# A change to a kernel

A Trainium2 kernel in raw Bass. Each change is traced through the code before it is run; then its result is given, and at the end why.

## The inputs

From the reference program:

~~~python
kernel_name = 'mk_xattn_ffn_d1_seqx_r8_74f95d'
~~~

The reference program's inputs, by name, type and shape:

~~~text
x: float32 [4, 256, 256]
itok_BxS_13_99985: int32 [4, 256]
ctx_2048: float32 [4, 256, 256]
L0_ffn_router_w: float32 [16, 256]
L0_ffn_e_bias: float32 [16]
L0_ffn_gate_up_proj: float32 [16, 192, 256]
L0_ffn_down_proj: float32 [16, 256, 96]
L0_ffn_shared_gate_w: float32 [96, 256]
L0_ffn_shared_up_w: float32 [96, 256]
L0_ffn_shared_down_w: float32 [256, 96]
~~~

## The kernel

This version passes the check below. Parts that the changes do not touch are left out, as marked.

~~~python
from contextlib import ExitStack
import concourse.bass as bass
from concourse import mybir
F32 = mybir.dt.float32
F32R = mybir.dt.float32r
I32 = mybir.dt.int32
U8 = mybir.dt.uint8
BF16 = mybir.dt.bfloat16
ALU = mybir.AluOpType
ACT = mybir.ActivationFunctionType
AX = mybir.AxisListType
P = 128
TOKENS = 1024
D = 256
KC = D // P
HALF = 512
HALVES = TOKENS // HALF
TT = HALF // P
E1 = 4
VOCAB = 12500
PER_EXPERT = VOCAB // E1
EPS = 1e-5
E2 = 16
TOP = 4
I = 96
CH = E2 * I // P
ITEMS = CH + 1
RW = I
SHK = P + I
# ... lines 30 to 36 stand in the diff
STAGE = 1024
SLOTS = 4
# ... lines 39 to 52 stand in the diff
        def sem(name):
            return ctx.enter_context(nc.semaphore(name))
        x = sb("x", [P, HALVES * TT, D])
        xt = sb("xt", [P, KC, TOKENS])
        stage = sb("stage", [P, SLOTS, STAGE])
        ctx_hi = sb("ctx_hi", [P, E1, KC, D], F32R)
        ctx_lo = sb("ctx_lo", [P, E1, KC, D], F32R)
        gu_hi = sb("gu_hi", [P, GU], F32R)
        gu_lo = sb("gu_lo", [P, GU], F32R)
        wd_hi = sb("wd_hi", [P, ITEMS, D], F32R)
        wd_lo = sb("wd_lo", [P, ITEMS, D], F32R)
        consts_sb = sb("consts_sb", [P, P + E2 + GROUPS])
        pick_rows = sb("pick_rows", [P, GROUPS, GROUP], F32R)
        warm = sb("warm", [P, HALF], BF16)
# ... lines 67 to 75 stand in the diff
        xn_lo = sb("xn_lo", [P, HALVES, KC, HALF], F32R)
        act_sb = sb("act_sb", [P, 2, HALF])
        prod = sb("prod", [P, 2, HALF])
        hid = sb("hid", [P, 2, HALF])
# ... lines 80 to 82 left out
        bias = sb("bias", [P, E2])
# ... lines 84 to 89 left out
        wsume = sb("wsume", [P, TT])
        winv = sb("winv", [P, TT])
        comb = sb("comb", [P, TT, E2])
        comb_parts = sb("comb_parts", [P, TT, 2 * E2], F32R)
# ... lines 94 to 100 stand in the diff
        ids_in, xt_in, bias_in, consts_in = sem("ids_in"), sem("xt_in"), sem("bias_in"), sem("consts_in")
        out_written = sem("out_written")
        w_hi, w_lo = sem("w_hi"), sem("w_lo")
# ... lines 104 to 110 stand in the diff
        h1_high = sem("h1_high")
        z_picked = sem("z_picked")
        x1_done = sem("x1_done")
        rw_done, logits_done, scored, combined, combt_done = sem("rw_done"), sem("logits_done"), sem("scored"), sem("combined"), sem("combt_done")
        gate_done, up_done, silu_done, prod_done = sem("gate_done"), sem("up_done"), sem("silu_done"), sem("prod_done")
        hid_done, hhi_done, hlo_done, down_done = sem("hid_done"), sem("hhi_done"), sem("hlo_done"), sem("down_done")
        acc_done, out_ready = sem("acc_done"), sem("out_ready")
        early = 8
        items = [(0, c) for c in range(early + 1)] + [(1, 0)]
        items += [(0, c) for c in range(early + 1, ITEMS)] + [(1, c) for c in range(1, ITEMS)]
# ... lines 121 to 130 stand in the diff
            if g == place[1, 0] - 2:
                side_order += [("n2", 1, 0, 4), ("n2", 1, 1, 5)]
            if g == place[1, 0] + 1:
                side_order += [("router", 1, 0, 5)]
            if g == place[1, 1] - 1:
                side_order += [("combt", 1, 0, 5)]
        side_at = {u[:3]: n for n, u in enumerate(side_order)}
        def wait_side_read(eng, b, n):
            before = [u for u in side_order[:n] if u[3] == b]
            if not before:
                return
            what, h, k, _ = before[-1]
            if what in ("n1", "n2"):
# ... lines 144 to 151 stand in the diff
                eng.wait_ge(prod_done, routed(place[h, k]))
            elif what == "router":
# ... lines 154 to 159 stand in the diff
            return I if c == 0 else P
        def gu_cols(c, k, up):
            if c == 0:
                at = k * SHK + up * P
                return slice(at, at + I)
            at = SH + (c - 1) * CW + (k * 2 + up) * P
            return slice(at, at + P)
        def outs(h):
            last = h == HALVES - 1
# ... lines 169 to 178 stand in the diff
            eng.wait_ge(h1_done if layer == 1 else x1_done, h * KC + m + 1)
        downs = [place[h, c] for h in range(HALVES) for c in range(ITEMS)]
        downs_at = {g: [g] for g in range(N)}
        downs_at[place[1, 0]] = []
# ... lines 183 to 186 left out
        def routed(g):
            return sum(c > 0 for _, c in items[:g + 1])
        def wait_down(eng, g):
            h, c = items[g]
            if c == ITEMS - 1:
                eng.wait_ge(acc_done, (h + 1) * KC)
# ... lines 193 to 201 stand in the diff
            if what == "ctx":
                e = at // (KC * D)
                st = st.rearrange("p (k f) -> p k f", k=KC)
                return ctx_d[:, e], st, ctx_hi[:, e], ctx_lo[:, e]
            if what == "gu":
                return gu_d[:, at:at + cols], st, gu_hi[:, at:at + cols], gu_lo[:, at:at + cols]
            if what == "wd0":
                st = stage[0:I, n % SLOTS, 0:cols]
                return wd0_d, st, wd_hi[0:I, 0], wd_lo[0:I, 0]
# ... lines 211 to 216 stand in the diff
            def load_piece(n):
                if n >= SLOTS:
                    sp.wait_ge(w_hi, n - SLOTS + 1)
                    sp.wait_ge(w_lo, n - SLOTS + 1)
                dram, st, _, _ = piece_aps(n)
                sp.dma_start(st, dram).then_inc(slot_in[n % SLOTS], 16)
            sp.dma_start(x[:, 0:TT // 2], x_d[:, 0:TT // 2]).then_inc(x_in[0], 16)
            sp.dma_start(x[:, TT // 2:TT], x_d[:, TT // 2:TT]).then_inc(x_in[1], 16)
            load_piece(0)
            sp.dma_start(consts_sb[:], consts_d).then_inc(consts_in, 16)
            for n in range(1, SLOTS):
# ... lines 228 to 238 stand in the diff
                    s = slice(h * HALF + t.start, h * HALF + t.stop)
                    sp.dma_start(out_d[:, k, s], xt[:, k, s]).then_inc(out_written, 16)
            for h in range(HALVES):
                write_output(h)
            sp.wait_ge(out_written, 16 * sum(len(outs(h)) for h in range(HALVES)))
        @block.gpsimd
        def _(pool):
            nc.gpsimd.memset(warm[:], 0.0).then_inc(warm_set, 1)
            nc.gpsimd.memset(power[:], -0.5).then_inc(consts, 1)
            nc.gpsimd.memset(biased[:, :, E2:], SENTINEL).then_inc(consts, 1)
            pool.wait_ge(consts, 2)
            def low_part(n):
# ... lines 251 to 275 stand in the diff
                act.wait_ge(slot_in[n % SLOTS], 16 * (n // SLOTS + 1))
                _, st, hi, _ = piece_aps(n)
                nc.scalar.activation(hi, st, ACT.Copy).then_inc(w_hi, 1)
            def x_high(what, h, k):
                act.wait_ge(side_done, side_at[what, h, k] + 1)
                if what == "n2":
                    act.wait_ge(z_done, (mixed[1, h, KC - 1] + 1) * E1)
                nc.scalar.activation(xn_hi[:, h, k], side_bank(what, h, k)[:], ACT.Copy).then_inc(xhi_done, 1)
            def first_z(n):
# ... lines 285 to 308 stand in the diff
                    nc.scalar.activation(x[:, at:at + TT // KC].rearrange("p t d -> p (t d)"),
                                         side_bank("x1", h, pair)[:], ACT.Copy).then_inc(x1_copied, 1)
            def router_logits(h):
                act.wait_ge(gate_done, place[h, 0] + 1)
                if h:
                    act.wait_ge(side_done, side_at["router", h - 1, 0] + 1)
                nc.scalar.activation(logits[RW:, :], gate_bank(place[h, 0])[RW:, :], ACT.Copy).then_inc(logits_done, 1)
            def silu_gate(g):
# ... lines 317 to 320 left out
                else:
                    act.wait_ge(h1_done, HALVES * KC)
                nc.scalar.activation(act_sb[0:w, g % 2], gate_bank(g)[0:w, :], ACT.Silu).then_inc(silu_done, 1)
            def hid_high(g):
                w = widths(items[g][1])
                act.wait_ge(hid_done, g + 1)
                if g in former:
                    wait_down(act, former[g])
                elif g < RING:
# ... lines 330 to 374 stand in the diff
                    x_high("n2", 1, 1)
                if g == place[1, 0] + 2:
                    score(1)
                if g == place[1, 0]:
                    router_logits(1)
                silu_gate(g)
                if g == 1:
# ... lines 382 to 387 stand in the diff
        @block.vector
        def _(dve):
            steps = [0]
            def step(ins):
# ... lines 392 to 423 stand in the diff
                dve.wait_ge(side_done, side_at[what, h, k] + 1)
                nc.vector.tensor_tensor(xn_lo[:, h, k], side_bank(what, h, k)[:], xn_hi[:, h, k].bitcast(F32),
                                        ALU.subtract).then_inc(xlo_done, 1)
            def thresholds(h, experts=range(1, E1)):
                dve.wait_ge(ids_in, 16)
                for e in experts:
                    last = step(nc.vector.tensor_scalar(beyond[:, e - 1, h * HALF:(h + 1) * HALF],
                                                        ids[:, h * HALF:(h + 1) * HALF],
                                                        float(e * PER_EXPERT), None, ALU.is_ge))
                return last
            def pick(n, masked, experts=range(1, E1)):
                h = mixes[n][1]
                dve.wait_ge(z_first, n + 1)
                dve.wait_ge(dstep, masked)
                for e in experts:
                    dve.wait_ge(z_done, n * E1 + e + 1)
# ... lines 440 to 446 stand in the diff
                dve.wait_ge(z_silu, b + 1)
                last = step(nc.vector.tensor_tensor(hid[:, b % 2], act_sb[:, n % 2], prod[:, n % 2], ALU.mult))
                dve.wait_ge(dstep, last)
                nc.vector.tensor_scalar(h_hi[:, b], hid[:, b % 2], 1.0, None, ALU.mult).then_inc(h1_high, 1)
                dve.wait_ge(h1_high, b + 1)
                nc.vector.tensor_tensor(h_lo[:, b], hid[:, b % 2], h_hi[:, b].bitcast(F32),
                                        ALU.subtract).then_inc(h1_done, 1)
            def add_block_1(n):
                _, h, m = mixes[n]
                dve.wait_ge(xt_in, 16)
                dve.wait_ge(z_picked, (n + 1) * (E1 - 1))
                o = xt[:, m, h * HALF:(h + 1) * HALF]
                nc.vector.tensor_tensor(o, prod[:, n % 2], o, ALU.add).then_inc(x1_done, 1)
            def router_low_rows():
                n = gu_piece(0)
                dve.wait_ge(w_hi, n + 1)
                dve.wait_ge(w_lo, n + 1)
                hi, lo = (w[:, 0:SH].rearrange("p (k c) -> p k c", k=KC) for w in (gu_hi, gu_lo))
                nc.vector.tensor_copy(hi[:, :, RW + E2:RW + 2 * E2], lo[:, :, RW:RW + E2].bitcast(F32)).then_inc(rw_done, 1)
            def mark_best(h):
                dve.wait_ge(scored, h + 1)
                dve.wait_ge(consts, 2)
                dve.wait_ge(bias_in, 16)
                last = step(nc.vector.tensor_tensor(
                    biased[:, :, 0:E2], scores[:], bias[:].unsqueeze(1).to_broadcast([P, TT, E2]), ALU.add))
                dve.wait_ge(dstep, last)
                for t in range(TT):
                    last = step(nc.vector.max(best[:, t], biased[:, t, 0:E2]))
                dve.wait_ge(dstep, last)
                last = step(nc.vector.memset(best[:, :, TOP:], SENTINEL))
                dve.wait_ge(dstep, last)
                for t in range(TT):
                    last = step(nc.vector.match_replace(marked[:, t], best[:, t], biased[:, t], MARK))
                return last
            def normalise_scores(h, marks):
# ... lines 482 to 484 left out
                last = step(nc.vector.scalar_tensor_tensor(out=weight[:], in0=marked[:, :, 0:E2], scalar=MARK, in1=scores[:],
# ... lines 486 to 489 left out
                last = step(nc.vector.tensor_scalar(wsume[:], wsum[:], 1e-20, None, ALU.add))
                dve.wait_ge(dstep, last)
                last = step(nc.vector.reciprocal(winv[:], wsume[:]))
                dve.wait_ge(dstep, last)
                last = step(nc.vector.tensor_tensor(comb[:], weight[:], winv[:].unsqueeze(2).to_broadcast([P, TT, E2]), ALU.mult))
                dve.wait_ge(dstep, last)
                high, low = comb_parts[:, :, 0:E2], comb_parts[:, :, E2:]
                last = step(nc.vector.tensor_copy(high, comb[:]))
# ... lines 498 to 506 left out
                nc.vector.tensor_tensor(prod[:, g % 2], act_sb[:, g % 2], side_bank("spread", *items[g])[:], ALU.mult).then_inc(prod_done, 1)
            def hidden_2(g):
# ... lines 509 to 517 left out
                nc.vector.tensor_tensor(hid[0:w, g % 2], src, up_bank(g)[0:w, :], ALU.mult).then_inc(hid_done, 1)
            def hid_low(g):
                w = widths(items[g][1])
                dve.wait_ge(hhi_done, g + 1)
                nc.vector.tensor_tensor(h_lo[0:w, slot[g]], hid[0:w, g % 2], h_hi[0:w, slot[g]].bitcast(F32),
                                        ALU.subtract).then_inc(hlo_done, 1)
            def output(h):
                for n, (k, t) in enumerate(outs(h)):
                    dve.wait_ge(acc_done, h * KC + k + 1)
                    o = xt[:, k, h * HALF + t.start:h * HALF + t.stop]
                    nc.vector.tensor_tensor(o, acc[k][:, t], o, ALU.add).then_inc(out_ready, 1)
            for n, tiles in enumerate((range(TT // 2), range(TT // 2, TT))):
# ... lines 530 to 536 stand in the diff
            x_low("n1", 0, 1)
# ... lines 538 to 578 stand in the diff
                    x_low("n2", 1, 0)
                    x_low("n2", 1, 1)
                product(g)
# ... lines 582 to 584 left out
                if g == place[1, 1] + 1:
                    output(0)
                hid_low(g)
# ... lines 588 to 594 stand in the diff
                    normalise_scores(1, marks)
            output(1)
        @block.tensor
        def _(pe):
            def side_wait(what, h, c):
                u = side_at[what, h, c]
                b = side_order[u][3]
                wait_side_read(pe, b, u)
                return bank[b]
# ... lines 604 to 610 stand in the diff
                        if t == TT - 1:
# ... lines 612 to 625 stand in the diff
                    parts = [(xn_hi[:, h, k], xn_lo[:, h, k]) for k in range(KC)]
                else:
                    parts = [(h_hi[:, h * KC + k], h_lo[:, h * KC + k]) for k in range(KC)]
                def operands(k, low):
                    if layer == 1:
# ... lines 631 to 681 stand in the diff
                for t in range(TT):
                    ins = nc.tensor.matmul(b[:, t * E2:(t + 1) * E2], logits[RW:, t * P:(t + 1) * P],
                                           consts_sb[RW:, P:P + E2], start=True, stop=True)
                ins.then_inc(side_done, 1)
            def combine_transposes(h):
                pe.wait_ge(combined, h + 1)
                b = side_wait("combt", h, 0)
                for t in range(TT):
                    ins = nc.tensor.transpose(b[0:2 * E2, t * P:(t + 1) * P], comb_parts[:, t].bitcast(F32), consts_sb[:, 0:P])
                ins.then_inc(side_done, 1)
            def spread_weights(g):
                h, c = items[g]
                pe.wait_ge(pick_rows_set, 1)
                pe.wait_ge(combt_done, h + 1)
                b = side_wait("spread", h, c)
                rows = pick_rows[:, (c - 1) * P // GROUP:c * P // GROUP].rearrange("p g r -> p (g r)")
                nc.tensor.matmul(b[:], rows, combt[:, h], start=True, stop=True).then_inc(side_done, 1)
            def gate_or_up(g, up):
                h, c = items[g]
                w = widths(c)
                if h == 0:
                    n = gu_piece(c)
                    pe.wait_ge(w_hi, n + 1)
# ... lines 705 to 720 stand in the diff
                out = (up_bank if up else gate_bank)(g)
                for k in range(KC):
                    cols = gu_cols(c, k, up)
# ... lines 724 to 731 stand in the diff
                    ins = nc.tensor.matmul(out[0:rows, :], gu_hi[:, wide], xn_lo[:, h, k], start=False, stop=(k == KC - 1))
                ins.then_inc(up_done if up else gate_done, 1)
            def down(g, outputs=range(KC)):
                h, c = items[g]
                w = widths(c)
                if h == 0:
                    n = wd_piece(c)
# ... lines 739 to 745 stand in the diff
                for k in outputs:
                    cols = slice(k * P, (k + 1) * P)
                    pe.wait_ge(hhi_done, g + 1)
                    nc.tensor.matmul(acc[k][:], wd_lo[0:w, c, cols], hi, start=(c == 0), stop=False)
                    nc.tensor.matmul(acc[k][:], wd_hi[0:w, c, cols], hi, start=False, stop=False)
                    pe.wait_ge(hlo_done, g + 1)
                    ins = nc.tensor.matmul(acc[k][:], wd_hi[0:w, c, cols], lo, start=False, stop=(c == ITEMS - 1))
                    if c == ITEMS - 1:
                        ins.then_inc(acc_done, 1)
                if c < ITEMS - 1 and KC - 1 in outputs:
                    ins.then_inc(down_done, 1)
            pe.wait_ge(warm_set, 1)
            for _ in range(WARM_UP):
                nc.tensor.matmul(bank[7][:], warm[:, 0:P], warm[:], start=True, stop=True)
# ... lines 760 to 780 stand in the diff
                    x1_transposes(1, 1)
                if g == place[1, 0] - 2:
                    norm_transposes("n2", 3, 1)
                if g == place[1, 0] + 1:
                    router(1)
# ... lines 786 to 793 left out
def kernel(**inputs):
# ... lines 795 to 799 left out
    gate = gup[:, :I, :].reshape(E2 * I, D)
    up = gup[:, I:, :].reshape(E2 * I, D)
    def feature_major(*mats):
        return np.stack([m.T.reshape(KC, P, m.shape[0]).transpose(1, 0, 2) for m in mats], axis=2)
    router = a["L0_ffn_router_w"]
# ... lines 805 to 808 left out
    for part in range(2):
# ... lines 810 to 829 left out
~~~

## The check

Each version is built for the chip and then run in the instruction-level simulator with its race detector on. The run must end, and the outputs must be finite and agree with the reference within bounds. A version can fail by a data race, a semaphore race, a deadlock, NaN or inf, wrong values, a read of memory that it has not written, or a refusal by the build. The simulator fills memory that was never written with NaN and refuses most reads of bytes that still belong to an earlier tile.

## Change 1, to the kernel above

~~~diff
--- before.py
+++ after.py
@@ -30,7 +30,7 @@
 SH = KC * SHK
 CW = 2 * KC * P
 GU = SH + CH * CW
-WARM_UP = 12
+WARM_UP = 20
 LAG = 2
 SENTINEL = -3.0e38
 MARK = 3.0e38
@@ -39,14 +39,19 @@
 GROUP = 32
 GROUPS = E2 * I // GROUP
 RING = HALVES * KC
+NORMS = 2 * HALVES
+BY_VECTOR = (0, 2)
 def weight_pieces():
     pieces = [("ctx", e * KC * D, KC * D) for e in range(E1)]
-    pieces += [("gu", 0, SH)] + [("gu", c, STAGE) for c in range(SH, GU, STAGE)]
-    pieces += [("wd0", 0, D)] + [("wd", c, STAGE) for c in range(0, CH * D, STAGE)]
+    pieces += [("gu", 0, SH), ("gu", SH, STAGE), ("wd0", 0, D)]
+    for c in range(0, CH, STAGE // D):
+        pieces += [("wd", c * D, STAGE)]
+        pieces += [("gu", SH + at * CW, STAGE) for at in range(c + 2, min(c + 6, CH), STAGE // CW)]
     return pieces
 def build(nc, x_d, xt_d, ids_d, ctx_d, bias_d, gu_d, wd0_d, wd_d, consts_d, out_d):
     pieces = weight_pieces()
-    last_piece = {what: n for n, (what, _, _) in enumerate(pieces)}
+    piece_at = {(what, at): n for n, (what, at, _) in enumerate(pieces)}
+    early_pieces = 9
     with ExitStack() as ctx:
         def sb(name, shape, dt=F32):
             return ctx.enter_context(nc.sbuf_tensor(name, shape, dt))
@@ -67,9 +72,10 @@
         ids = sb("ids", [P, TOKENS], I32)
         beyond = sb("beyond", [P, E1 - 1, TOKENS], U8)
         stats = sb("stats", [P, TT, 6])
-        meanvar = sb("meanvar", [P, TT, 2])
-        vareps = sb("vareps", [P, TT])
-        rstd = sb("rstd", [P, TT])
+        meanvar = sb("meanvar", [P, NORMS, TT, 2])
+        vareps = sb("vareps", [P, NORMS, TT])
+        rstd = sb("rstd", [P, NORMS, TT])
+        shift = sb("shift", [P, NORMS, TT])
         power = sb("power", [P, TT])
         xn = sb("xn", [P, TT, D])
         xn_hi = sb("xn_hi", [P, HALVES, KC, HALF], F32R)
@@ -94,7 +100,7 @@
         combt = sb("combt", [P, HALVES, HALF], F32R)
         bank = [ctx.enter_context(nc.psum_tensor(f"bank{n}", [P, HALF], F32)) for n in range(8)]
         work = bank[0:4]
-        side = bank[4:6]
+        first_ring = bank[0:4] + bank[6:8]
         acc = bank[6:8]
         x_in = [sem(f"x_in{n}") for n in range(3)]
         slot_in = [sem(f"slot_in{s}") for s in range(SLOTS)]
@@ -104,7 +110,9 @@
         consts, warm_set = sem("consts"), sem("warm_set")
         combt_zero, pick_rows_set, x1_copied = sem("combt_zero"), sem("pick_rows_set"), sem("x1_copied")
         dstep = sem("dstep")
-        varied, powered, normed = sem("varied"), sem("powered"), sem("normed")
+        varied, powered, shifted = sem("varied"), sem("powered"), sem("shifted")
+        normed_v, normed_a = sem("normed_v"), sem("normed_a")
+        x1_turned = sem("x1_turned")
         side_done = sem("side_done")
         xhi_done, xlo_done = sem("xhi_done"), sem("xlo_done")
         z_done, z_first, z_silu, h1_done = sem("z_done"), sem("z_first"), sem("z_silu"), sem("h1_done")
@@ -121,10 +129,11 @@
         N = len(items)
         place = {item: g for g, item in enumerate(items)}
         side_order = [("n1", 0, 0, 4), ("n1", 0, 1, 5), ("n1", 1, 0, 4), ("n1", 1, 1, 5),
-                      ("x1", 0, 0, 6), ("x1", 0, 1, 7), ("n2", 0, 0, 4), ("n2", 0, 1, 5),
-                      ("router", 0, 0, 5), ("combt", 0, 0, 5)]
+                      ("n2", 0, 0, 4), ("n2", 0, 1, 5), ("router", 0, 0, 5), ("combt", 0, 0, 5)]
         for g in range(1, N):
-            if items[g][1] > 0:
+            if g == 2:
+                side_order += [("spread", *items[1], 5)]
+            if g > 1 and items[g][1] > 0:
                 side_order += [("spread", *items[g], 4 + g % 2)]
             if g == 2:
                 side_order += [("x1", 1, 0, 4), ("x1", 1, 1, 5)]
@@ -144,8 +153,6 @@
                 count = (HALVES * KC if what == "n2" else 0) + h * KC + k + 1
                 eng.wait_ge(xhi_done, count)
                 eng.wait_ge(xlo_done, count)
-            elif what == "x1" and h == 0:
-                eng.wait_ge(normed, TT * (HALVES + h + 1))
             elif what == "x1":
                 eng.wait_ge(x1_copied, k + 1)
             elif what == "spread":
@@ -154,6 +161,24 @@
                 eng.wait_ge(scored, h + 1)
             else:
                 eng.wait_ge(combt_done, h + 1)
+        ring_order = [("z", n, e) for n in range(6) for e in range(E1)]
+        ring_order += [("z", 6, 0), ("z", 6, 1), ("x1", 0, 0), ("x1", 0, 1), ("z", 6, 2), ("z", 6, 3)]
+        ring_order += [("z", 7, 0), ("z", 7, 1), ("gate", 0, 0), ("up", 0, 0), ("z", 7, 2), ("z", 7, 3)]
+        ring_at = {u: n for n, u in enumerate(ring_order)}
+        def ring_bank(what, n, e):
+            return first_ring[ring_at[what, n, e] % len(first_ring)]
+        def wait_ring_read(eng, what, n, e):
+            at = ring_at[what, n, e] - len(first_ring)
+            if at < 0:
+                return
+            what, n, e = ring_order[at]
+            if what == "z" and e == 0:
+                eng.wait_ge(z_first, n + 1)
+            elif what == "z":
+                eng.wait_ge(z_picked, n * (E1 - 1) + e)
+            elif what == "x1":
+                eng.wait_ge(normed_v, (HALVES + 1) * len(BY_VECTOR))
+                eng.wait_ge(normed_a, (HALVES + 1) * (TT - len(BY_VECTOR)))
         def side_bank(what, h, c):
             return bank[side_order[side_at[what, h, c]][3]]
         def widths(c):
@@ -169,10 +194,10 @@
             parts = [2 if last and k == KC - 1 else 1 for k in range(KC)]
             return [(k, slice(n * HALF // parts[k], (n + 1) * HALF // parts[k])) for k in range(KC) for n in range(parts[k])]
         def gu_piece(c):
-            return last_piece["ctx"] + 1 + (0 if c == 0 else 1 + (c - 1) * CW // STAGE)
+            return piece_at["gu", 0 if c == 0 else SH + (c - 1) * CW // STAGE * STAGE]
         def wd_piece(c):
-            return last_piece["wd0"] + (0 if c == 0 else 1 + (c - 1) * D // STAGE)
-        mixes = [(1, 0, 0), (1, 0, 1), (1, 1, 0), (2, 0, 0), (2, 0, 1), (1, 1, 1), (2, 1, 0), (2, 1, 1)]
+            return piece_at["wd0", 0] if c == 0 else piece_at["wd", (c - 1) * D // STAGE * STAGE]
+        mixes = [(layer, h, m) for layer in (1, 2) for h in range(HALVES) for m in range(KC)]
         mixed = {mix: n for n, mix in enumerate(mixes)}
         def wait_mixed(eng, n):
             layer, h, m = mixes[n]
@@ -193,9 +218,9 @@
             else:
                 eng.wait_ge(down_done, downs.index(g) + 1 - h)
         def gate_bank(g):
-            return acc[0] if g == 0 else work[2 * ((g + 1) % 2)]
+            return work[2 * ((g + 1) % 2)]
         def up_bank(g):
-            return acc[1] if g == 0 else work[2 * ((g + 1) % 2) + 1]
+            return work[2 * ((g + 1) % 2) + 1]
         def piece_aps(n):
             what, at, cols = pieces[n]
             st = stage[:, n % SLOTS, 0:cols]
@@ -211,6 +236,16 @@
             hi = wd_hi[:, 1:, :].rearrange("p c d -> p (c d)")[:, at:at + cols]
             lo = wd_lo[:, 1:, :].rearrange("p c d -> p (c d)")[:, at:at + cols]
             return wd_d[:, at:at + cols], st, hi, lo
+        def tile_to_norm(n, t):
+            if n != HALVES:
+                return x[:, n % HALVES * TT + t]
+            at = t % (TT // KC) * D
+            return ring_bank("x1", 0, t // (TT // KC))[:, at:at + D]
+        def wait_normed(eng, n, t):
+            if t in BY_VECTOR:
+                eng.wait_ge(normed_v, n * len(BY_VECTOR) + BY_VECTOR.index(t) + 1)
+            else:
+                eng.wait_ge(normed_a, n * (TT - len(BY_VECTOR)) + t // 2 + 1)
         block = ctx.enter_context(nc.Block())
         @block.sync
         def _(sp):
@@ -228,11 +263,10 @@
                 load_piece(n)
             sp.dma_start(x[:, TT:], x_d[:, TT:]).then_inc(x_in[2], 16)
             sp.dma_start(ids[:], ids_d.partition_broadcast(P)).then_inc(ids_in, 16)
+            sp.dma_start(xt[:], xt_d).then_inc(xt_in, 16)
+            sp.dma_start(bias[:], bias_d.partition_broadcast(P)).then_inc(bias_in, 16)
             for n in range(SLOTS, len(pieces)):
                 load_piece(n)
-                if n == 6:
-                    sp.dma_start(xt[:], xt_d).then_inc(xt_in, 16)
-                    sp.dma_start(bias[:], bias_d.partition_broadcast(P)).then_inc(bias_in, 16)
             def write_output(h):
                 for n, (k, t) in enumerate(outs(h)):
                     sp.wait_ge(out_ready, h * KC + n + 1)
@@ -251,25 +285,32 @@
                 pool.wait_ge(w_hi, n + 1)
                 pool.wait_ge(slot_in[n % SLOTS], 16 * (n // SLOTS + 1))
                 _, st, hi, lo = piece_aps(n)
-                nc.gpsimd.tensor_tensor(lo, st, hi.bitcast(F32), ALU.subtract).then_inc(w_lo, 1)
-            def rstd_of(n, cols=slice(0, TT)):
-                pool.wait_ge(varied, n + 1)
-                if n >= 2:
-                    pool.wait_ge(normed, TT * (n - 1))
-                nc.gpsimd.tensor_tensor(rstd[:, cols], vareps[:, cols], power[:, cols], ALU.pow).then_inc(powered, 1)
+                if pieces[n][2] < STAGE:
+                    nc.gpsimd.tensor_tensor(lo, st, hi.bitcast(F32), ALU.subtract).then_inc(w_lo, 1)
+                    return
+                for part in range(2):
+                    s = slice(part * STAGE // 2, (part + 1) * STAGE // 2)
+                    ins = nc.gpsimd.tensor_tensor(lo[:, s], st[:, s], hi[:, s].bitcast(F32), ALU.subtract)
+                ins.then_inc(w_lo, 1)
+            def rstd_of(n, count, cols=slice(0, TT)):
+                pool.wait_ge(varied, count)
+                nc.gpsimd.tensor_tensor(rstd[:, n, cols], vareps[:, n, cols], power[:, cols], ALU.pow).then_inc(powered, 1)
             nc.gpsimd.memset(combt[:].bitcast(F32), 0.0).then_inc(combt_zero, 1)
-            rstd_of(0, slice(0, TT // 2))
-            rstd_of(1, slice(TT // 2, TT))
+            rstd_of(0, 1, slice(0, TT // 2))
+            rstd_of(0, 2, slice(TT // 2, TT))
             for n in range(E1):
                 low_part(n)
-            rstd_of(2)
-            for n in range(E1, len(pieces)):
-                if n == last_piece["wd"] - 1:
-                    rstd_of(3)
-                low_part(n)
+            rstd_of(1, 3)
             pool.wait_ge(consts_in, 16)
             nc.gpsimd.tensor_copy(pick_rows[:], consts_sb[:, P + E2:].unsqueeze(2).to_broadcast([P, GROUPS, GROUP])).then_inc(pick_rows_set, 1)
-            rstd_of(4)
+            for n in range(E1, early_pieces):
+                low_part(n)
+            rstd_of(2, 4)
+            low_part(early_pieces)
+            low_part(early_pieces + 1)
+            rstd_of(3, 5)
+            for n in range(early_pieces + 2, len(pieces)):
+                low_part(n)
         @block.scalar
         def _(act):
             def high_part(n):
@@ -285,24 +326,35 @@
                 act.wait_ge(z_done, n * E1 + 1)
                 if n >= 2:
                     wait_mixed(act, n - 2)
-                nc.scalar.activation(prod[:, n % 2], work[0][:], ACT.Copy).then_inc(z_first, 1)
+                nc.scalar.activation(prod[:, n % 2], ring_bank("z", n, 0)[:], ACT.Copy).then_inc(z_first, 1)
+            def apply_norm(n, tiles=range(TT)):
+                act.wait_ge(shifted, n + 2 if n > 0 or tiles[0] > 0 else 1)
+                if n > 0:
+                    what, hh = [("n1", 0), ("n1", 1), ("n2", 0)][n - 1]
+                    act.wait_ge(side_done, side_at[what, hh, 1] + 1)
+                for t in tiles:
+                    if t not in BY_VECTOR:
+                        nc.scalar.activation(xn[:, t], tile_to_norm(n, t), ACT.Identity, bias=shift[:, n, t:t + 1],
+                                             scale=rstd[:, n, t:t + 1]).then_inc(normed_a, 1)
             def silu_z(n):
                 act.wait_ge(z_picked, (n + 1) * (E1 - 1))
                 if n >= 2:
-                    wait_mixed(act, max(k for k in range(n) if mixes[k][0] == 1 and k % 2 == n % 2))
+                    wait_mixed(act, n - 2)
                 nc.scalar.activation(act_sb[:, n % 2], prod[:, n % 2], ACT.Silu).then_inc(z_silu, 1)
             def score(h):
+                nc.scalar.preload_act_table(ACT.Sigmoid)
                 act.wait_ge(side_done, side_at["router", h, 0] + 1)
                 if h:
                     act.wait_ge(combined, h)
                 nc.scalar.activation(scores[:].rearrange("p t e -> p (t e)"),
                                      side_bank("router", h, 0)[:, 0:TT * E2], ACT.Sigmoid).then_inc(scored, 1)
+                nc.scalar.preload_act_table(ACT.Silu)
             def combine_rows(h):
                 act.wait_ge(combt_zero, 1)
                 act.wait_ge(side_done, side_at["combt", h, 0] + 1)
                 nc.scalar.activation(combt[0:2 * E2, h], side_bank("combt", h, 0)[0:2 * E2, :], ACT.Copy).then_inc(combt_done, 1)
             def copy_x1(h):
-                act.wait_ge(normed, HALVES * TT)
+                act.wait_ge(normed_v, HALVES * len(BY_VECTOR))
                 for pair in range(KC):
                     act.wait_ge(side_done, side_at["x1", h, pair] + 1)
                     at = h * TT + pair * (TT // KC)
@@ -330,45 +382,42 @@
                     act.wait_ge(z_done, (mixed[2, g // KC, KC - 1] + 1) * E1)
                 nc.scalar.activation(h_hi[0:w, slot[g]], hid[0:w, g % 2], ACT.Copy).then_inc(hhi_done, 1)
             nc.scalar.preload_act_table(ACT.Silu)
+            apply_norm(0, range(TT // 2))
             high_part(0)
+            apply_norm(0, range(TT // 2, TT))
             high_part(1)
-            high_part(2)
             x_high("n1", 0, 0)
             x_high("n1", 0, 1)
+            high_part(2)
             high_part(3)
             first_z(0)
+            apply_norm(1)
+            silu_z(0)
+            first_z(1)
             x_high("n1", 1, 0)
             x_high("n1", 1, 1)
-            high_part(4)
-            silu_z(0)
-            high_part(5)
-            first_z(1)
-            high_part(6)
             silu_z(1)
             first_z(2)
-            high_part(7)
-            high_part(8)
+            high_part(4)
             silu_z(2)
             first_z(3)
-            high_part(9)
-            high_part(10)
+            high_part(5)
+            silu_z(3)
             first_z(4)
-            high_part(11)
-            high_part(12)
-            high_part(13)
+            high_part(6)
+            high_part(7)
             first_z(5)
-            high_part(14)
-            silu_z(5)
-            for n in range(15, len(pieces)):
-                high_part(n)
+            high_part(8)
+            first_z(6)
+            apply_norm(2)
+            first_z(7)
             x_high("n2", 0, 0)
             x_high("n2", 0, 1)
-            first_z(6)
             router_logits(0)
             silu_gate(0)
             score(0)
             hid_high(0)
-            first_z(7)
+            late_pieces = {1: 9, 2: 10, 3: 11, 5: 12, 6: 13, 7: 14}
             for g in range(1, N):
                 if g == place[1, 0] - 1:
                     x_high("n2", 1, 0)
@@ -382,6 +431,10 @@
                     combine_rows(0)
                 if g == 2:
                     copy_x1(1)
+                if g in late_pieces:
+                    high_part(late_pieces[g])
+                if g == 5:
+                    apply_norm(3)
                 if g == place[1, 1] - 1:
                     combine_rows(1)
                 hid_high(g)
@@ -392,32 +445,31 @@
                 steps[0] += 1
                 ins.then_inc(dstep, 1)
                 return steps[0]
-            def tile_to_norm(n, t):
-                if n != HALVES:
-                    return x[:, n % HALVES * TT + t]
-                at = t % (TT // KC) * D
-                return side_bank("x1", n - HALVES, t // (TT // KC))[:, at:at + D]
             def tile_stats(n, t):
                 if n > HALVES:
                     dve.wait_ge(x1_copied, t // (TT // KC) + 1)
                 elif n == HALVES:
-                    dve.wait_ge(side_done, side_at["x1", n - HALVES, t // (TT // KC)] + 1)
+                    dve.wait_ge(x1_turned, t // (TT // KC) + 1)
                 step(nc.vector.bn_stats(stats[:, t], tile_to_norm(n, t)))
-            def layer_norm_vars(tiles=range(TT)):
+            def layer_norm_vars(n, tiles=range(TT)):
                 dve.wait_ge(dstep, steps[0])
                 for t in tiles:
-                    step(nc.vector.bn_aggr(meanvar[:, t], stats[:, t]))
+                    step(nc.vector.bn_aggr(meanvar[:, n, t], stats[:, t]))
                 dve.wait_ge(dstep, steps[0])
                 s = slice(tiles[0], tiles[-1] + 1)
-                nc.vector.tensor_scalar(vareps[:, s], meanvar[:, s, 1], EPS, None, ALU.add).then_inc(varied, 1)
+                nc.vector.tensor_scalar(vareps[:, n, s], meanvar[:, n, s, 1], EPS, None, ALU.add).then_inc(varied, 1)
             def layer_norm_apply(n, tiles=range(TT)):
                 dve.wait_ge(powered, n + 2 if n > 0 or tiles[0] > 0 else 1)
+                s = slice(tiles[0], tiles[-1] + 1)
+                nc.vector.scalar_tensor_tensor(out=shift[:, n, s], in0=meanvar[:, n, s, 0], scalar=-1.0, in1=rstd[:, n, s],
+                                               op0=ALU.mult, op1=ALU.mult).then_inc(shifted, 1)
                 if n > 0:
                     what, hh = [("n1", 0), ("n1", 1), ("n2", 0)][n - 1]
                     dve.wait_ge(side_done, side_at[what, hh, 1] + 1)
                 for t in tiles:
-                    nc.vector.tensor_scalar(xn[:, t], tile_to_norm(n, t), meanvar[:, t, 0:1], rstd[:, t:t + 1],
-                                            ALU.subtract, ALU.mult).then_inc(normed, 1)
+                    if t in BY_VECTOR:
+                        nc.vector.tensor_scalar(xn[:, t], tile_to_norm(n, t), meanvar[:, n, t, 0:1], rstd[:, n, t:t + 1],
+                                                ALU.subtract, ALU.mult).then_inc(normed_v, 1)
             def x_low(what, h, k):
                 n = (HALVES * KC if what == "n2" else 0) + h * KC + k
                 dve.wait_ge(xhi_done, n + 1)
@@ -440,7 +492,7 @@
                     if e > 1:
                         dve.wait_ge(z_picked, n * (E1 - 1) + e - 1)
                     nc.vector.copy_predicated(prod[:, n % 2], beyond[:, e - 1, h * HALF:(h + 1) * HALF],
-                                              work[e][:]).then_inc(z_picked, 1)
+                                              ring_bank("z", n, e)[:]).then_inc(z_picked, 1)
             def hidden_1(n):
                 _, h, m = mixes[n]
                 b = h * KC + m
@@ -530,7 +582,7 @@
                 dve.wait_ge(x_in[n], 16)
                 for t in tiles:
                     tile_stats(0, t)
-                layer_norm_vars(tiles)
+                layer_norm_vars(0, tiles)
             for n, tiles in enumerate((range(TT // 2), range(TT // 2, TT))):
                 layer_norm_apply(0, tiles)
             x_low("n1", 0, 0)
@@ -538,41 +590,43 @@
             dve.wait_ge(x_in[2], 16)
             for t in range(TT):
                 tile_stats(1, t)
-            layer_norm_vars()
+            layer_norm_vars(1)
             masked = [thresholds(0)]
+            pick(0, masked[0], [1])
             layer_norm_apply(1)
-            pick(0, masked[0])
+            pick(0, masked[0], [2, 3])
+            hidden_1(0)
             x_low("n1", 1, 0)
             x_low("n1", 1, 1)
-            hidden_1(0)
-            for e in range(1, E1):
-                pick(1, masked[0], [e])
-                last = thresholds(1, [e])
-            masked.append(last)
+            pick(1, masked[0])
+            masked.append(thresholds(1))
             hidden_1(1)
             pick(2, masked[1])
             hidden_1(2)
-            router_low_rows()
-            for n in (3, 4):
+            pick(3, masked[1])
+            hidden_1(3)
+            for n in (4, 5):
                 pick(n, masked[0])
                 add_block_1(n)
-            pick(5, masked[1], [1])
+                if n == 4:
+                    router_low_rows()
+            pick(6, masked[1], [1])
             for t in range(TT):
                 tile_stats(2, t)
-            layer_norm_vars()
-            pick(5, masked[1], [2, 3])
+            layer_norm_vars(2)
+            pick(6, masked[1], [2])
             layer_norm_apply(2)
-            hidden_1(5)
+            pick(6, masked[1], [3])
+            add_block_1(6)
             x_low("n2", 0, 0)
             x_low("n2", 0, 1)
-            pick(6, masked[1])
-            add_block_1(6)
+            pick(7, masked[1], [1])
             hidden_2(0)
             hid_low(0)
+            pick(7, masked[1], [2])
             marks = mark_best(0)
-            pick(7, masked[1], [1])
             normalise_scores(0, marks)
-            pick(7, masked[1], [2, 3])
+            pick(7, masked[1], [3])
             add_block_1(7)
             for g in range(1, N):
                 if g == place[1, 0] - 1:
@@ -588,7 +642,7 @@
                 if g == 4:
                     for t in range(TT):
                         tile_stats(3, t)
-                    layer_norm_vars()
+                    layer_norm_vars(3)
                 if g == 5:
                     layer_norm_apply(3)
                 if g == place[1, 0] + 2:
@@ -604,7 +658,7 @@
             def norm_transposes(what, n, h):
                 banks = [side_wait(what, h, k) for k in range(KC)]
                 for t in range(TT):
-                    pe.wait_ge(normed, TT * n + t + 1)
+                    wait_normed(pe, n, t)
                     for k in range(KC):
                         ins = nc.tensor.transpose(banks[k][:, t * P:(t + 1) * P], xn[:, t, k * P:(k + 1) * P],
                                                   consts_sb[:, 0:P])
@@ -612,14 +666,18 @@
                             ins.then_inc(side_done, 1)
             def x1_transposes(h, pair):
                 pe.wait_ge(x1_done, (h + 1) * KC)
-                b = side_wait("x1", h, pair)
+                if h == 0:
+                    wait_ring_read(pe, "x1", 0, pair)
+                    b = ring_bank("x1", 0, pair)
+                else:
+                    b = side_wait("x1", h, pair)
                 for t in range(TT // KC):
                     at = h * HALF + (pair * (TT // KC) + t) * P
                     for k in range(KC):
                         ins = nc.tensor.transpose(b[:, t * D + k * P:t * D + (k + 1) * P], xt[:, k, at:at + P],
                                                   consts_sb[:, 0:P])
-                ins.then_inc(side_done, 1)
-            def mix(n, between=lambda: None, after=0, late=False):
+                ins.then_inc(x1_turned if h == 0 else side_done, 1)
+            def mix(n, between={}):
                 layer, h, m = mixes[n]
                 f = slice(m * P, (m + 1) * P)
                 if layer == 1:
@@ -631,51 +689,26 @@
                         pe.wait_ge(xlo_done if low else xhi_done, h * KC + k + 1)
                     else:
                         pe.wait_ge(h1_done if low else h1_high, h * KC + k + 1)
-                def bank_read(e):
-                    if n > 0 and e == 0:
-                        pe.wait_ge(z_first, n)
-                    elif n > 0:
-                        pe.wait_ge(z_picked, (n - 1) * (E1 - 1) + e)
                 def term(e, k, a, b, start=False, stop=False):
-                    return nc.tensor.matmul(work[e][:], (ctx_hi, ctx_lo)[a][:, e, k, f], parts[k][b], start=start, stop=stop)
-                if layer == 2 and m == 0:
-                    for e in range(E1):
-                        if e == 0:
-                            operands(0, False)
-                        bank_read(e)
-                        term(e, 0, 1, 0, start=True)
-                        term(e, 0, 0, 0)
-                        if e == 0:
-                            operands(0, True)
-                        term(e, 0, 0, 1)
-                    between()
-                    operands(1, False)
-                    groups = [range(E1)] if late else [[e] for e in range(E1)]
-                    for group in groups:
-                        for e in group:
-                            term(e, 1, 1, 0)
-                            term(e, 1, 0, 0)
-                        if group[0] == 0:
-                            operands(1, True)
-                        for e in group:
-                            term(e, 1, 0, 1, stop=True).then_inc(z_done, 1)
-                    return
+                    return nc.tensor.matmul(ring_bank("z", n, e)[:], (ctx_hi, ctx_lo)[a][:, e, k, f], parts[k][b],
+                                            start=start, stop=stop)
                 for e in range(E1):
                     if n == 0:
                         pe.wait_ge(w_hi, e + 1)
-                        pe.wait_ge(w_lo, e + 1)
-                    bank_read(e)
+                    wait_ring_read(pe, "z", n, e)
                     for k in range(KC):
                         if e == 0:
                             operands(k, False)
-                        term(e, k, 1, 0, start=(k == 0))
-                        term(e, k, 0, 0)
+                        term(e, k, 0, 0, start=(k == 0))
+                        if n == 0 and k == 0:
+                            pe.wait_ge(w_lo, e + 1)
+                        term(e, k, 1, 0)
                         if e == 0:
                             operands(k, True)
                         ins = term(e, k, 0, 1, stop=(k == KC - 1))
                     ins.then_inc(z_done, 1)
-                    if e == after:
-                        between()
+                    if e in between:
+                        between[e]()
             def router(h):
                 pe.wait_ge(logits_done, h + 1)
                 b = side_wait("router", h, 0)
@@ -705,16 +738,15 @@
                     pe.wait_ge(w_lo, n + 1)
                 if c == 0:
                     pe.wait_ge(rw_done, 1)
-                    pe.wait_ge(xhi_done, (HALVES + h + 1) * KC)
-                    pe.wait_ge(xlo_done, (HALVES + h + 1) * KC)
-                if g == 1 and not up:
+                if g == 0:
+                    wait_ring_read(pe, "up" if up else "gate", 0, 0)
+                elif g == 1 and not up:
                     pe.wait_ge(z_first, len(mixes))
-                    pe.wait_ge(z_picked, len(mixes) * (E1 - 1) - 2)
-                elif g == 2 and not up:
-                    pe.wait_ge(z_picked, len(mixes) * (E1 - 1))
-                elif g > 2 and up:
+                elif g == 1:
+                    pe.wait_ge(z_picked, (len(mixes) - 1) * (E1 - 1) + 1)
+                elif up:
                     pe.wait_ge(hid_done, g - 1)
-                elif g > 2:
+                else:
                     pe.wait_ge(silu_done, g - 1)
                     if items[g - 2][1] == 0:
                         pe.wait_ge(logits_done, items[g - 2][0] + 1)
@@ -724,8 +756,10 @@
                     wide = slice(cols.start, cols.start + P) if c == 0 and not up else cols
                     rows = wide.stop - wide.start
                     if c == 0:
+                        pe.wait_ge(xhi_done, (HALVES + h) * KC + k + 1)
                         nc.tensor.matmul(out[0:rows, :], gu_hi[:, wide], xn_hi[:, h, k], start=(k == 0), stop=False)
                         nc.tensor.matmul(out[0:w, :], gu_lo[:, cols], xn_hi[:, h, k], start=False, stop=False)
+                        pe.wait_ge(xlo_done, (HALVES + h) * KC + k + 1)
                     else:
                         nc.tensor.matmul(out[:], gu_lo[:, cols], xn_hi[:, h, k], start=(k == 0), stop=False)
                         nc.tensor.matmul(out[:], gu_hi[:, cols], xn_hi[:, h, k], start=False, stop=False)
@@ -739,7 +773,7 @@
                     pe.wait_ge(w_hi, n + 1)
                     pe.wait_ge(w_lo, n + 1)
                 if g == 0:
-                    pe.wait_ge(logits_done, 1)
+                    pe.wait_ge(z_picked, len(mixes) * (E1 - 1))
                 elif c == 0:
                     pe.wait_ge(out_ready, h * KC)
                 hi, lo = h_hi[0:w, slot[g]], h_lo[0:w, slot[g]]
@@ -760,21 +794,20 @@
             pe.wait_ge(consts_in, 16)
             norm_transposes("n1", 0, 0)
             mix(0)
-            mix(1, lambda: norm_transposes("n1", 1, 1))
-            for n in range(2, 5):
+            mix(1, {1: lambda: norm_transposes("n1", 1, 1)})
+            for n in range(2, 6):
                 mix(n)
-            mix(5, lambda: (x1_transposes(0, 0), x1_transposes(0, 1)), 1)
-            mix(6, lambda: norm_transposes("n2", 2, 0), late=True)
-            gate_or_up(0, False)
-            gate_or_up(0, True)
-            router(0)
-            mix(7)
+            mix(6, {1: lambda: (x1_transposes(0, 0), x1_transposes(0, 1))})
+            mix(7, {0: lambda: norm_transposes("n2", 2, 0),
+                    1: lambda: (gate_or_up(0, False), gate_or_up(0, True), router(0))})
             for g in range(1, N):
                 gate_or_up(g, False)
+                if g == 2:
+                    spread_weights(1)
+                gate_or_up(g, True)
                 if g == 1:
                     combine_transposes(0)
-                gate_or_up(g, True)
-                if items[g][1] > 0:
+                elif items[g][1] > 0:
                     spread_weights(g)
                 if g == 2:
                     x1_transposes(1, 0)
~~~

### Trace

1. Hunks in order.
   - `WARM_UP` goes from 12 to 20 (bank 7).
   - `weight_pieces` is reordered and `piece_at` replaces `last_piece`.
   - `meanvar`, `vareps` and `rstd` become per norm, and `shift` is new.
   - `first_ring` is banks 0-3, 6, 7.
   - `normed` splits into `normed_v` and `normed_a`; `shifted` and `x1_turned` are new.
   - `side_order` loses x1 of half 0 and moves spread 1.
   - `ring_order`, `ring_bank` and `wait_ring_read` are new.
   - `mixes` is reordered, and item 0 uses `work[2]` and `work[3]`.
   - The DMA of `xt` and `bias` moves earlier.
   - Pool splits 1024-wide low parts and places `rstd_of` anew.
   - ACT gains `apply_norm` and `late_pieces`.
   - DVE and PE orders follow.

2. Pieces. ctx is 0-3, gu0 is 4, gu(SH) is 5, wd0 is 6, and wd at 0 is 7. The gu pieces at 2 and 4 are 8 and 9. Then wd at 1024 is 10, gu at 6 and 8 are 11 and 12, wd at 2048 is 13, and gu at 10 is 14. That makes 15 pieces. `gu_piece(5)` asks for SH+2048, which is piece 9; `wd_piece(9)` asks for 2048, which is piece 13. Every key exists. ACT issues 0-8 before the loop and 9-14 at g = 1, 2, 3, 5, 6, 7. Chunk 5 needs piece 9 at g=5, and chunk 9 sits at g=10 with piece 12 issued at g=5. The counts hold.

3. Can Pool block a load? `rstd_of(3, 5)` follows low parts 9 and 10 and waits for `varied` 5, which DVE gives at g=4. Piece 11 is first used at g=7. Loading piece 14 needs `w_lo` 11, given by low part 10. No cycle arises. The split low part increments `w_lo` only on its second half. The Trainium skill (GPSIMD engine) says each core takes instruction N+1 after finishing its own share of N, and both halves use the same partitions, so the second completion covers the first.

4. Norm counters. `shifted` and `powered` become 1 and 2 for norm 0, then 3, 4, 5. The waits `n + 2` match. For n=2, t=0 PE waits `normed_v` 5, and for t=3 `normed_a` 2*2+1+1 = 6. Tiles 1 and 3 give `normed_a` n*2+1 and n*2+2. These agree. The `xn` overwrite waits `side_done` for the preceding norm's second bank on both engines. `shift` is written by DVE before ACT reads it, through `shifted`; `rstd` and the loaded `x` arrive through the same chain.

5. Ring slots. z(6,0) is entry 24 (slot 0) and z(6,1) is 25 (slot 1). x1 occupies 26 and 27 (slots 2 and 3, banks 2 and 3). z(6,2) and z(6,3) are 28 and 29 (banks 6 and 7). z(7,0) and z(7,1) are 30 and 31 (banks 0 and 1). gate and up are 32 and 33 (banks 2 and 3), and z(7,2) and z(7,3) are 34 and 35 (banks 6 and 7). `gate_bank(0)` is `work[2]`, bank 2, so the names agree. The gate waits x1 by `normed_v` 6 and `normed_a` 6. Item 1 in banks 0 and 1 waits `z_first` 8 and `z_picked` 22, the pick of z(7,1). `down(0)` waits `z_picked` 24 before banks 6 and 7 are used as accumulators. PE reuse is covered.

6. Does the interleaving deadlock? PE turns x1 after z(6,1), on `x1_done` 2 from DVE's mixes 4 and 5. DVE's stats wait `x1_turned`; Pool gives `powered` 4 after low part 8, which follows ACT's `high_part(8)`. DVE's pick of z(6,2) needs only PE beyond x1. ACT runs `first_z(6)`, `apply_norm(2)` and `first_z(7)`; z(7,0) precedes the n2 transposes on PE. The gate follows z(7,1), and `pick(7, masked[1], [1])` comes before `hidden_2(0)`. The score needs the router, and `hid_low(0)` needs ACT's `hid_high(0)` after the score. Every chain advances.

7. Loop sides. PE's `side_done` order is n1 (four), n2 (two), router, combt, spread 1 at g=2 between gate and up, spread 2, then x1 of half 1. That equals `side_order`. Spread 1 in bank 5 waits `combt_done` 1; x1 (1,1) in bank 5 waits `prod_done` 1; x1 (1,0) in bank 4 waits `prod_done` 2. DVE's product 1 needs spread 1, which precedes up(2). This closes.

8. `copy_x1(1)` waits `normed_v` 4 but not `normed_a`. ACT's own reads of tiles 5 and 7 in `apply_norm(1)` come earlier on ACT, and the later `side_done` waits cover PE's transposes that followed `normed_a`. It closes through that chain.

9. Who reads PSUM together? For n=2, `tile_to_norm` returns `ring_bank("x1", 0, t // (TT // KC))`: tiles 0 and 1 lie in bank 2, and tiles 2 and 3 in bank 3. `BY_VECTOR = (0, 2)` gives DVE tile 0 and ACT tile 1 of the same bank 2, on all 128 partitions, then tile 2 and tile 3 of bank 3.

10. Does anything order those pairs? DVE issues the `shift` operation with `.then_inc(shifted, 1)`, waits `side_done` 4, which is long met, and reads tile 0. ACT waits `act.wait_ge(shifted, n + 2 ...)`, i.e. 4, and the same `side_done`, then reads tile 1. `normed_v` and `normed_a` are awaited by PE, not between these two reads. Both start from the same event, so overlap is the expected schedule. The columns differ (0-255 against 256-511), but the Trainium skill (PSUM) says a collision is per bank and quadrant, with a ScalarE read against a VectorE read included, and at disjoint columns too. Norms 0, 1 and 3 read `x` in SBUF, so only norm 2 is exposed. In the code before, DVE alone applied norm 2. What remains uncertain is whether the detector counts two reads; the check names bank conflicts.

11. Other new operands: `Identity` with `[P,1]` bias and scale is a form the Trainium skill gives for ScalarE. `scalar_tensor_tensor` on small SBUF slices is legal, and space growth is tiny.

12. Weighing: waits, counts, pieces and ring reuse all close, and no deadlock or stale read appears. The single open place is the unordered ACT and DVE reading of banks 2 and 3 in norm 2. The forecast is a PSUM bank conflict, with a pass left possible if reads against reads are not counted.

Verdict before the run: it fails with a data race (chance of passing: 45 in 100).

### Result

The version failed with a data race.

~~~text
PsumBankConflict: PSUM bank conflict (core 0): Activation READ(bank2) and the earlier DVE READ(bank2) both use PSUM bank 2, partitions 0-31, and nothing orders them: the earlier instruction is DVE instruction #82 and engine Activation is only synchronized with DVE instructions through #81.
Prior Instruction I-644 : DVE TensorScalarPtr wait:S[side_done]>=4 out=[dt.float32@xn_set:[[1024, 128], [1, 256]]] in=[dt.float32@bank2_set:[[512, 128], [1, 256]], dt.float32@meanvar_set+16:[[32, 128], [1, 1]], dt.float32@rstd_set+8:[[16, 128], [1, 1]]] op0=AluOpType.subtract reverse0=False op1=AluOpType.mult reverse1=False apply_transpose=False is_tensor_scalar_addr=False is_scalar_tensor_tensor=False is_tensor_tensor_scan=False negate_second_output=False  update:S[normed_v]++1
Current Instruction I-248 : ACT Activation wait:S[side_done]>=4 out=[dt.float32@xn_set+256:[[1024, 128], [1, 256]]] in=[dt.float32@bank2_set+256:[[512, 128], [1, 256]], dt.float32@shift_set+9:[[16, 128], [1, 1]], dt.float32@rstd_set+9:[[16, 128], [1, 1]], 0] func=ActivationFunctionType.Identity  update:S[normed_a]++1
~~~

## Why change 1 failed

Another version passed the same check. Against the failing version (the hunks that bear on the fault; 2 others are left out):

~~~diff
--- before.py
+++ after.py
@@ -40,7 +40,7 @@
 GROUPS = E2 * I // GROUP
 RING = HALVES * KC
 NORMS = 2 * HALVES
-BY_VECTOR = (0, 2)
+BY_VECTOR = ((0, 2), (0, 2), (0, 1), (0, 2))
 def weight_pieces():
     pieces = [("ctx", e * KC * D, KC * D) for e in range(E1)]
     pieces += [("gu", 0, SH), ("gu", SH, STAGE), ("wd0", 0, D)]
@@ -242,10 +242,9 @@
             at = t % (TT // KC) * D
             return ring_bank("x1", 0, t // (TT // KC))[:, at:at + D]
         def wait_normed(eng, n, t):
-            if t in BY_VECTOR:
-                eng.wait_ge(normed_v, n * len(BY_VECTOR) + BY_VECTOR.index(t) + 1)
-            else:
-                eng.wait_ge(normed_a, n * (TT - len(BY_VECTOR)) + t // 2 + 1)
+            mine = t in BY_VECTOR[n]
+            before = sum((u in BY_VECTOR[n]) == mine for u in range(t))
+            eng.wait_ge(normed_v if mine else normed_a, n * TT // 2 + before + 1)
         block = ctx.enter_context(nc.Block())
         @block.sync
         def _(sp):
@@ -333,7 +332,7 @@
                     what, hh = [("n1", 0), ("n1", 1), ("n2", 0)][n - 1]
                     act.wait_ge(side_done, side_at[what, hh, 1] + 1)
                 for t in tiles:
-                    if t not in BY_VECTOR:
+                    if t not in BY_VECTOR[n]:
                         nc.scalar.activation(xn[:, t], tile_to_norm(n, t), ACT.Identity, bias=shift[:, n, t:t + 1],
                                              scale=rstd[:, n, t:t + 1]).then_inc(normed_a, 1)
             def silu_z(n):
@@ -433,11 +432,11 @@
                     copy_x1(1)
                 if g in late_pieces:
                     high_part(late_pieces[g])
-                if g == 5:
-                    apply_norm(3)
                 if g == place[1, 1] - 1:
                     combine_rows(1)
                 hid_high(g)
+                if g == 5:
+                    apply_norm(3)
         @block.vector
         def _(dve):
             steps = [0]
@@ -467,7 +466,7 @@
                     what, hh = [("n1", 0), ("n1", 1), ("n2", 0)][n - 1]
                     dve.wait_ge(side_done, side_at[what, hh, 1] + 1)
                 for t in tiles:
-                    if t in BY_VECTOR:
+                    if t in BY_VECTOR[n]:
                         nc.vector.tensor_scalar(xn[:, t], tile_to_norm(n, t), meanvar[:, n, t, 0:1], rstd[:, n, t:t + 1],
                                                 ALU.subtract, ALU.mult).then_inc(normed_v, 1)
             def x_low(what, h, k):
~~~

In norm 2, `tile_to_norm` returns PSUM: `ring_bank("x1", 0, t // (TT // KC))`. Entries 26 and 27 of the ring give slots 2 and 3, so tiles 0 and 1 share bank 2 and tiles 2 and 3 share bank 3. `BY_VECTOR = (0, 2)` gives DVE tile 0 and ACT tile 1.

DVE writes `shift`, incrementing `shifted` to 4, then reads tile 0. ACT waits for `shifted` 4 and `side_done` 4, then reads tile 1. So ACT is ordered behind the `shift` write (likely DVE #81) but not behind the tile-0 read that the message names, #82.

The repair's `(0, 1)` for norm 2, used by `if t in BY_VECTOR[n]:` and `if t not in BY_VECTOR[n]:`, leaves bank 2 to DVE and bank 3 to ACT. That cures the conflict; the rewritten `wait_normed` keeps PE's per-tile counts true.

The rule is in the message, and the Trainium skill's PSUM page has it measured: a ScalarE and a VectorE read of one bank and quadrant collide even at disjoint columns, raising an error and mostly returning wrong data. A run on a chip would be harmed if the reads overlap.

A second fault lies behind it, not run. At g = 5 ACT's `apply_norm(3)` waits for `shifted` 5 before `hid_high(5)`, while DVE's `hid_low(5)` waits for `hhi_done` 6 before `layer_norm_apply(3)`: a deadlock. The repair puts `apply_norm(3)` after `hid_high(g)`.

The trace in hindsight. The forecast was right. Step 10, on step 9's bank map, decided it: the two engines' reads follow the same `shifted` increment and nothing separates them. The result settles its open doubt: the checker counts a read against a read. Step 10's "the check names bank conflicts" is false: the check as printed names data races and does not mention banks; only the message does.

Step 12 is false in "no deadlock or stale read appears": at g = 5 ACT waits for `shifted` 5 ahead of the `hid_high(5)` that raises `hhi_done` to 6, and DVE waits for that 6 ahead of the `shift` write that raises `shifted` to 5. Step 6's "Every chain advances" is false for the same cycle, since it never followed `apply_norm(3)`. The passing version does not have it. The other counts recompute as written.

To carry over. When work on PSUM tiles is split between ScalarE and VectorE, map each engine's tiles to banks, because two reads at disjoint columns of one bank still need an order. When a per-norm step moves onto a second engine's queue, check its wait against what the producing engine must first receive from that queue.
